# A change to a kernel

A Trainium2 kernel in raw Bass. Each change is traced through the code before it is run; then its result is given, and at the end why.

## The inputs

From the reference program:

~~~python
kernel_name = 'mk_sandwich_d1_jaxref_r8_d37a5f'
~~~

The reference program's inputs, by name, type and shape:

~~~text
L0_attn_x: float32 [1, 2048, 128]
L0_attn_Wq: float32 [128, 128]
L0_attn_bq: float32 [128]
L0_attn_Wk: float32 [128, 128]
L0_attn_bk: float32 [128]
L0_attn_Wv: float32 [128, 128]
L0_attn_bv: float32 [128]
L0_attn_Wo: float32 [128, 128]
L0_attn_bo: float32 [128]
L0_ffn_Wqkv: float32 [6, 128, 3072]
L0_ffn_q_scale: float32 [6, 64]
L0_ffn_k_scale: float32 [6, 64]
L0_ffn_Wo: float32 [6, 1024, 128]
L0_ffn_ln_g: float32 [6, 128]
L0_ffn_ln_b: float32 [6, 128]
L0_ffn_W1: float32 [6, 128, 682]
L0_ffn_b1: float32 [6, 682]
L0_ffn_W2: float32 [6, 341, 128]
L0_ffn_b2: float32 [6, 128]
~~~

## The kernel

This version passes the check below. Parts that the changes do not touch are left out, as marked.

~~~python
from contextlib import ExitStack
import numpy as np
import concourse.bass as bass
from concourse import mybir
F32 = mybir.dt.float32
BF16 = mybir.dt.bfloat16
ALU = mybir.AluOpType
ACT = mybir.ActivationFunctionType
AX = mybir.AxisListType
P = 128
T, C = 2048, 128
NT = T // P
EPS = 1e-5
H1, D1 = 16, 8
HG, NHG = 4, 4
NPAIR = 9
ROWS = NPAIR * D1
QC = 512
NQC = T // QC
SCALE1 = 1.0 / float(np.sqrt(np.float32(D1)))
L, H, DH, W = 6, 16, 64, 32
INNER = H * DH
FF = int(C * 4 * 2 / 3)
WPT = P // W
NTILE = L * NT
PHASES = 4
QK_SCALE = 8.0
NEG = -3.0e38
def constants():
    half = np.arange(0, DH, 2, dtype=np.float64)
    freq = 1.0 / 10000.0 ** (half / DH)
    base = (half + 0.4 * DH) / (1.4 * DH)
    p = np.arange(P)[:, None, None] + P * np.arange(PHASES)[:, None] - P * PHASES // 2
    ang = np.concatenate([p * freq, p * freq], -1)
    grow = base ** (p / (W // 2))
# ... lines 36 to 50 left out
    a = np.arange(W)
    now = np.where(a[None, :] > a[:, None], NEG, 0)
    before = np.where(a[None, :] < a[:, None], NEG, 0)
    pattern = np.zeros((P, 2 * W))
    pattern[:W] = np.concatenate([before, now], 1)
# ... lines 56 to 58 left out
    for m in range(P):
        row = m % W + (0 if m // W % 2 else W)
        select[row, :, m] = 1
    for m in range(W):
        select[W + m, 0, m], select[2 * W + m, 0, m] = 0, 1
    r = np.arange(P)
    tri_q = np.where(r[None, :] > r[:, None], NEG, 0)
    tri_k = np.zeros((P, QC))
    tri_k[:, :QC - P] = NEG
    tri_k[:, QC - P:] = np.where(r[:, None] > r[None, :], NEG, 0)
    f = lambda x: np.ascontiguousarray(x, dtype=np.float32)
    b = lambda x: np.ascontiguousarray((f(x).view(np.uint32) >> 16).astype(np.uint16))
    return {
        "c_rot": f(rot), "c_back": f(back), "c_centre": f(centre), "c_pattern": b(pattern),
        "c_select": b(select), "c_tri_q": b(tri_q), "c_tri_k": b(tri_k),
# ... lines 74 to 76 left out
LEAD = 70
CLOSE = 26
CHUNKS = ((0, 1), (1, 2), (2, 4))
def items_of(unit):
    pieces = [("max", unit, h, t, c) for t in range(4 * unit, 4 * unit + 4) for h in range(HG) for c in range(1 + (t >= NT // 2))]
    return pieces + [("turn", unit)]
def schedule():
    steps = [(qc, kt) for qc in range(NQC) for kt in range(QC // P * (qc + 1))]
# ... lines 85 to 90 left out
    def busy(engine, start, cost):
        clock[engine] = max(clock[engine], start) + cost
        return clock[engine]
    while score < HG * len(every) or part < len(items) or pv < len(every) or pending:
        can = []
        if score < HG * len(every):
            k, qc, kt = every[score // HG]
            if (k, qc) in unit_end:
                at = max(unit_end[k, qc], exp_end[score - 3] if score >= 3 else 0)
                can.append((max(at, clock["pe"]), 0 if clock["act"] < clock["pe"] + 60 else 3, "score"))
        if pv < len(every) and HG * (pv + 1) <= score and not (every[pv][2] == 0 and pending):
            at = exp_end[HG * (pv + 1) - 1]
            if every[pv][2] == 0 and pv:
                at = max(at, pv_end[-1] + 250)
            can.append((max(at, clock["pe"]), 1 if pv + 2 <= score // HG else 2, "pv"))
        if pending:
            can.append((max(pending[0][0], clock["pe"]), 0, "out"))
        if part < len(items) and items[part][0] in stack_end:
            k, kind, unit, *i = items[part]
            at = max(stack_end[k], part_end[part - 2] if part >= 2 else 0)
            if kind == "turn":
                at = max(at, part_end[part - 1] + 50)
            late = maxed < scored + HG * LEAD
            can.append((max(at, clock["pe"]), (0 if late else 2) if clock["dve"] < clock["pe"] + 100 else 4, "part"))
        begin, _, what = min(can, key=lambda c: (max(c[0], clock["pe"] + 8), c[1], c[2]))
        if what == "score":
# ... lines 117 to 120 left out
            if s >= 2:
                end = max(end, pv_end[s - 2] if len(pv_end) > s - 2 else 0)
            exp_end.append(busy("act", end + 15, 10 + 13 * width))
            order.append((k, "score", s % len(steps), score % HG))
# ... lines 125 to 135 left out
        elif what == "out":
            _, k, qc = pending.pop(0)
            busy("dve", busy("pe", begin, 55) + 10, 90)
            order.append((k, "out", qc))
        else:
            k, kind, unit, *i = items[part]
            if kind == "max":
                width = min(8, i[1] + 1 - 8 * i[2])
                part_end.append(busy("dve", busy("pe", begin, 6 * width + 8) + 10, 18 + 13 * width))
                maxed += width
            else:
                part_end.append(busy("dve", busy("pe", begin, 20) + 10, 130))
                unit_end[k, unit] = part_end[-1] + 500
            order.append(items[part])
            part += 1
    after = [(CLOSE, "yT", 0)]
# ... lines 152 to 155 left out
    for s, what, c in sorted(after, key=lambda i: (i[0], i[1] != "xT", i[2])):
        at = next((n for n, i in enumerate(order) if i == (NHG - 1, "score", s, 0)), len(order) - 1)
        order.insert(at, (NHG - 1, what, c))
    order += [(NHG - 1, what, NQC - 1) for what in ("yT", "z", "xT")]
    return steps, order
def build(nc, a, out):
    steps, order = schedule()
    NS = len(steps)
    index = {i: n for n, i in enumerate(i for u in range(NQC) for i in items_of(u))}
    NPC = len(index)
    nc.disable_value_cache = True
    with ExitStack() as ctx:
        def sb(name, shape, dt=F32):
            return ctx.enter_context(nc.sbuf_tensor(name, shape, dt))
        def sem(name):
            return ctx.enter_context(nc.semaphore(name))
        bank = ctx.enter_context(nc.psum_tensor("bank", [P, 8, 512], F32))
        qk_parts = nc.dram_tensor("qk_parts", (2, 3, P, T), BF16, kind="Internal").ap()
        max_parts = nc.dram_tensor("max_parts", (NHG * NQC, 3, HG * 4, P), BF16, kind="Internal").ap()
        x = sb("x", [P, NT, C])
        kept = sb("kept", [P, NT, C])
        ident = sb("ident", [P, P])
        identb = sb("identb", [P, P], BF16)
        stat = sb("stat", [P, 6, NT])
# ... lines 180 to 191 left out
        centre = sb("centre", [P, P])
        mean = sb("mean", [P, 1])
        one = sb("one", [P, 1])
        pattern = sb("pattern", [P, 2 * W], BF16)
# ... lines 196 to 199 left out
        def part(*shape, dt=F32):
            size = int(np.prod(shape)) // (2 if dt == BF16 else 1)
            v = arena[:, used[0]:used[0] + size]
            used[0] += size
            assert used[0] <= 30976, used
            if dt != F32:
                v = v.bitcast(dt)
            if len(shape) == 1:
                return v
            names = "abcdef"[:len(shape)]
            return v.rearrange(f"p ({' '.join(names)}) -> p {' '.join(names)}",
                               **{n: d for n, d in zip(names[1:], shape[1:])})
        qst = part(2, HG, T, dt=BF16)
        kst = part(2, HG, T, dt=BF16)
        ring = part(8, QC)
        _ = part(QC, 4)
# ... lines 216 to 247 left out
        part(2)
        qT = part(8, P)
        kT = part(2, 8, W + P)
        vv = part(2, WPT, 8, DH)
        prob = part(8, 2, 2 * W)
        probT = part(8, P)
        att = part(8, 2, DH)
        attT = part(8, P)
# ... lines 256 to 291 left out
        k_passed = sem("k_passed")
        k_proj = sem("k_proj")
        k_rn = sem("k_rn")
        k_rot = sem("k_rot")
# ... lines 296 to 311 left out
        out_done = sem("out_done")
        pT_read = sem("pT_read")
        pT_ready = sem("pT_ready")
        parts_out = [sem(f"parts_out_{b}") for b in range(4)]
# ... lines 316 to 320 left out
        pv_done = sem("pv_done")
        pv_ready = sem("pv_ready")
        qT_read = sem("qT_read")
        qT_ready = sem("qT_ready")
        q_copied = sem("q_copied")
# ... lines 326 to 328 left out
        q_norm = sem("q_norm")
        q_proj = sem("q_proj")
        q_rn = sem("q_rn")
        q_rot = sem("q_rot")
# ... lines 333 to 344 left out
        s_max = sem("s_max")
        s_ready = sem("s_ready")
        s_rsum = sem("s_rsum")
        s_sub = sem("s_sub")
# ... lines 349 to 355 left out
        v_copied = sem("v_copied")
# ... lines 357 to 392 left out
        NCONST = 12
        NSTACK = 19
        block = ctx.enter_context(nc.Block())
        def weights_q(sp, l):
            sp.dma_start(wqk[:, 0:INNER], a["L0_ffn_Wqkv"][l, :, 0:INNER]).then_inc(wq_loaded, 16)
        def weights_k(sp, l):
            sp.dma_start(wqk[:, INNER:2 * INNER], a["L0_ffn_Wqkv"][l, :, INNER:2 * INNER]).then_inc(wk_loaded, 16)
        def weights_qk(sp, l):
            weights_q(sp, l)
            weights_k(sp, l)
        def weights_v(sp, l):
            sp.dma_start(wv[:, :], a["L0_ffn_Wqkv"][l, :, 2 * INNER:3 * INNER]).then_inc(wv_loaded, 16)
        def weights_o(sp, l):
            sp.dma_start(wo[:, :, :], a["L0_ffn_Wo"][l].rearrange("(k p) n -> p k n", p=P)).then_inc(wo_loaded, 16)
        def weights_1(sp, l):
            sp.dma_start(w1[:, :], a["L0_ffn_W1"][l]).then_inc(w1_loaded, 16)
        def weights_2(sp, l):
            sp.dma_start(w2[:, 0:2], a["L0_ffn_W2"][l, 0:2 * P].rearrange("(k p) n -> p k n", p=P)).then_inc(w2_loaded, 16)
            sp.dma_start(w2[0:FF - 2 * P, 2], a["L0_ffn_W2"][l, 2 * P:FF]).then_inc(w2_loaded, 16)
        def biases(sp):
            with nc.allow_non_contiguous_dma(reason="biases by partition, once"):
                for i in range(2):
                    for c in range(3):
                        m = min(P, FF - P * c)
                        src = a["L0_ffn_b1"][:, FF * i + P * c:FF * i + P * c + m].rearrange("l p -> p l")
                        sp.dma_start(b1[0:m, :, i, c], src).then_inc(bias_in, 16)
                sp.dma_start(b2[:, :], a["L0_ffn_b2"].rearrange("l c -> c l")).then_inc(bias_in, 16)
        def wait(eng, what, value):
            if not isinstance(value, int) or value > 0:
                eng.wait_ge(what, value)
        def on(n, lag):
            return not isinstance(n, int) or 0 <= n - lag < NTILE
        def at(t, l, lag):
            return (t - lag) % NT, l - (1 if t < lag else 0)
        def flat(eng, it):
            for n in range(NTILE + 4):
                it(n, n % NT, n // NT)
        def tab(l, t, s, cs):
            return table[:, t % PHASES, bass.ds(l, 1), s, cs, :]
        def turned_back(t):
            return t > 0 and t % PHASES == 0
        def passes(t, l):
            full = NT - NT // PHASES
            return full * l + sum(i % PHASES != 0 for i in range(t))
        def returns(t, l):
            full = NT // PHASES - 1
            return full * l + sum(turned_back(i) for i in range(t))
        def first_query(qc, kt):
            return P * max(0, kt - QC // P * qc) if qc else 0
        def stack(eng, g, slot, sides, lo, hi, done):
            for s in sides:
                dst = kst if s else qst
                for i in range(3):
                    for j in range(3):
                        r = (3 * i + j) * D1
                        part = qk_parts[s, j if s else i].rearrange("(g h d) t -> d g h t", g=NHG, h=HG)
                        eng.dma_start(dst[r:r + D1, bass.ds(slot, 1), :, lo:hi], part[:, bass.ds(g, 1), :, lo:hi]).then_inc(done, 16)
        def clear_maxima(eng, slot, done):
            eng.dma_start(qst[ROWS:ROWS + 3, bass.ds(slot, 1)],
                          a["c_zeros"].rearrange("r (s h t) -> r s h t", s=1, h=HG)).then_inc(done, 16)
        def ones_row(eng, slot, done):
            eng.dma_start(kst[ROWS:ROWS + 3, slot], a["c_ones"].rearrange("r (h t) -> r h t", h=HG)).then_inc(done, 16)
        @block.sync
        def _(sp):
# ... lines 457 to 463 left out
            def parts(b):
                cols = slice(QC * b, QC * b + QC)
                for s, p3 in ((0, parts_q), (1, parts_k)):
                    for i in range(3):
                        sp.wait_ge(parts_ready, 6 * b + 3 * s + i + 1)
                        sp.dma_start(qk_parts[s, i, :, cols], p3[i][:, cols]).then_inc(parts_out[b], 16)
            def maxima(g, slot, u):
                sp.wait_ge(mpart_ready, NQC * g + u + 1)
                unit = max_parts[bass.ds(NQC * g + u, 1)]
                sp.dma_start(unit.rearrange("g i m q -> m (g i) q"), mpart).then_inc(max_out, 16)
                sp.wait_ge(max_out, 16 * (NQC * g + u + 1))
                wait(sp, max_in, 16 * (NQC * g + u))
                sp.dma_start(qst[ROWS:ROWS + 3, bass.ds(slot, 1), :, QC * u:QC * u + QC],
                             unit.rearrange("g i (h t) q -> i g h (t q)", h=HG)).then_inc(max_in, 16)
# ... lines 478 to 495 left out
            def copied(n, m):
                par = n % 2
                wait(sp, v_read, 2 * n + m + 1)
                for odd in range(2):
                    r = DH * odd
                    sp.dma_start(vv[r:r + W, par, 2 * m], vv[r:r + W, par, 2 * m + 1]).then_inc(v_copied, 16)
                    if m == 0:
                        sp.dma_start(vv[r + W:r + 2 * W, par, 2], vv[r + W:r + 2 * W, par, 1]).then_inc(v_copied, 16)
            def passed(n):
                wait(sp, pv_ready, n)
                wait(sp, v_passed, 32 * n)
                for odd in range(2):
                    r = DH * odd + W
                    sp.dma_start(vv[r:r + W, 1 - n % 2, 0], vv[r:r + W, n % 2, 3]).then_inc(v_passed, 16)
            def ends_layer(m):
                return 0 <= m < NTILE and m % NT == NT - 1 and m // NT + 1 < L
            for n in range(NTILE + 3):
                if ends_layer(n):
                    sp.wait_ge(q_proj, n + 1)
                    weights_q(sp, n // NT + 1)
                if 1 <= n <= NTILE:
# ... lines 517 to 527 left out
                if ends_layer(n):
                    sp.wait_ge(k_proj, n + 1)
                    weights_k(sp, n // NT + 1)
                if ends_layer(n - 3):
# ... lines 532 to 540 left out
        def _(gp):
            gp.dma_start(ident[:, :], a["c_ident"]).then_inc(ident_in, 16)
            for dst, n in ((rot[:, :, :], "rot"), (back[:, :], "back"), (centre[:, :], "centre"), (mean[:, :], "mean"),
                           (pattern[:, :], "pattern"), (select[:, :, :], "select"),
                           (trik, "tri_k"), (triq, "tri_q")):
# ... lines 546 to 576 left out
            gp.wait_ge(oT_read, NHG * NQC)
            gp.memset(kT, 0.0).then_inc(tiles_clear, 1)
            gp.memset(vv, 0.0).then_inc(tiles_clear, 1)
            def it(n, t, l):
                def sine(s, copied, rotated, done):
                    gp.wait_ge(copied, n + 1)
                    wait(gp, rotated, n)
                    gp.tensor_tensor(rots[:, s], raw_qk[:, s], tab(l, t, s, 1).to_broadcast([P, H, DH]), ALU.mult).then_inc(done, 1)
# ... lines 585 to 588 left out
                if on(n, 0) and t % PHASES:
                    gp.wait_ge(kT_read, 2 * n)
                    wait(gp, s_ready, n - 1)
                    last = kT[:, 1 - t % 2, :, P:P + W]
                    gp.tensor_tensor(kT[:, t % 2, :, 0:W], last, one[:, :].unsqueeze(2).to_broadcast([P, 8, W]), ALU.mult).then_inc(k_passed, 1)
                if on(n, 0):
                    gp.wait_ge(k_copied, n + 1)
# ... lines 596 to 600 left out
        def _(act):
            def norm_sqrt(i):
                act.wait_ge(sumsq_ready, i + 1)
                act.activation(stat[:, 5, :], stat[:, 4, :], ACT.Sqrt).then_inc(sqrt_ready, 1)
# ... lines 605 to 619 left out
            def exps(k):
                for s, (qc, kt) in enumerate(steps):
                    lo = first_query(qc, kt)
                    for h in range(HG):
                        u = HG * s + h
                        act.wait_ge(score_ready, HG * NS * k + u + 1)
                        if h == 0:
                            act.wait_ge(pv_done, NS * k + (s - 1 if s >= 2 else 0))
                        act.activation(ring[:, u % 8, lo:QC], bank[:, 4 + u % 3, lo:QC], ACT.Exp,
                                       scale=SCALE1).then_inc(exp_done, 1)
# ... lines 630 to 632 left out
            def scale(i):
                c = slice(4 * (i // 2), 4 * (i // 2) + 4)
                act.wait_ge(mean_square, i + 1)
                act.activation(stat[:, 5, c], stat[:, 4, c], ACT.Ln).then_inc(mean_log, 1)
                act.wait_ge(mean_log, i + 1)
                act.activation(stat[:, 2, c], stat[:, 5, c], ACT.Exp, scale=-0.5).then_inc(scale_ready, 1)
# ... lines 639 to 644 left out
            def it(n, t, l):
                def copied(s, projected, sined, squared, done):
                    act.wait_ge(projected, n + 1)
                    wait(act, sined, n)
                    wait(act, squared, n)
                    act.activation(raw_qk[:, s].rearrange("p h d -> p (h d)"),
                                   bank[:, 2 * s:2 * s + 2, :].rearrange("p b n -> p (b n)"), ACT.Copy).then_inc(done, 1)
                def values(k, m):
                    act.wait_ge(v_proj, 2 * k + m + 1)
                    wait(act, pv_ready, k - 1)
                    wait(act, v_copied, 96 * (k - 1))
                    wait(act, v_passed, 32 * (k - 1))
                    act.activation(vv[:, (t + m) % 2, 2 * m + 1], bank[:, 7, :].rearrange("p (k d) -> p k d", k=8),
                                   ACT.Copy).then_inc(v_read, 1)
                def inverse_norm(s, summed, normed, floor, ln, done):
                    act.wait_ge(summed, n + 1)
                    act.activation(floored[:, s], ss[:, s], ACT.Relu, bias=below[:, 0:1]).then_inc(floor, 1)
                    act.wait_ge(floor, n + 1)
                    act.activation(logs[:, s], floored[:, s], ACT.Ln, bias=tiny[:, 0:1]).then_inc(ln, 1)
                    act.wait_ge(ln, n + 1)
                    wait(act, normed, n)
                    act.activation(rn[:, s], logs[:, s], ACT.Exp, scale=-0.5).then_inc(done, 1)
                def turned(b, src, dst, ready, value, done):
                    act.wait_ge(ready, value)
                    act.activation(dst, bank[:, src + b, :].rearrange("p (k t) -> p k t", k=4), ACT.Copy).then_inc(done, 1)
                if on(n, 0):
                    copied(0, q_proj, q_sin, q_sq, q_copied)
                if on(n, 3):
                    act.activation(fetch[:, 0:1], eps[:, 0:1], ACT.Gelu)
                    act.wait_ge(xg_ready, n - 2)
                    wait(act, a_ready, n - 3)
                    act.activation(xn2[:, :], xcg[:, :], ACT.Identity, bias=ln_b[:, bass.ds(at(t, l, 3)[1], 1)]).then_inc(ln_ready, 1)
                if on(n, 1):
                    values(n - 1, 1)
                    wait(act, s_ready, n - 2)
                    wait(act, k_passed, passes(*at(t, l, 1)))
                    turned(0, 2, kT[:, (t + 1) % 2, 0:4, W:W + P], kT_ready, 2 * (n - 1) + 2, kT_read)
                if on(n, 2):
                    wait(act, wo_ready, n - 2)
                    turned(0, 4, attT[:, 0:4, :], aT_ready, 2 * (n - 2) + 1, attT_read)
                if on(n, 1):
                    turned(1, 2, kT[:, (t + 1) % 2, 4:8, W:W + P], kT_ready, 2 * (n - 1) + 2, kT_read)
                if on(n, 2):
                    turned(1, 4, attT[:, 4:8, :], aT_ready, 2 * (n - 2) + 2, attT_read)
                if on(n, 3):
                    act.wait_ge(gate_ready, n - 2)
                    wait(act, hT_ready, 3 * (n - 3))
                    for c in range(3):
                        m = min(P, FF - P * c)
                        act.activation(gg[0:m, c, :], bank[0:m, 7, P * c:P * c + P], ACT.Gelu,
                                       bias=b1[0:m, bass.ds(at(t, l, 3)[1], 1), 1, c]).then_inc(gelu_ready, 1)
                act.add_instruction(mybir.InstLoadActFuncSet(name=nc.get_next_instruction_name(), act_func_set_id=6))
                if on(n, 0):
                    inverse_norm(0, q_ss, q_norm, q_floor, q_ln, q_rn)
                    copied(1, k_proj, k_sin, k_sq, k_copied)
                if on(n, 1):
                    act.wait_ge(s_sub, n)
                    act.activation(prob[:, :, :, :], prob[:, :, :, :], ACT.Exp).then_inc(s_exp, 1)
                if on(n, 0):
                    wait(act, s_ready, n)
                    turned(1, 0, qT[:, 4:8, :], qT_ready, 2 * n + 1, qT_read)
                    values(n, 0)
                if on(n, 2):
# ... lines 708 to 712 left out
                if on(n, 0):
                    turned(0, 0, qT[:, 0:4, :], qT_ready, 2 * n + 2, qT_read)
                if on(n, 1):
                    wait(act, pv_ready, n - 1)
                    turned(1, 4, probT[:, 4:8, :], pT_ready, 2 * (n - 1) + 2, pT_read)
                if on(n, 2):
                    act.wait_ge(var_ready, n - 1)
# ... lines 720 to 723 left out
                if on(n, 0) and turned_back(t):
                    act.wait_ge(back_ready, returns(t, l) + 1)
                    wait(act, s_ready, n - 1)
                    act.activation(kT[:, t % 2, :, 0:W], bank[:, 6, P:P + 8 * W].rearrange("p (k t) -> p k t", k=8),
                                   ACT.Copy).then_inc(back_read, 1)
                if on(n, 1):
                    turned(0, 4, probT[:, 0:4, :], pT_ready, 2 * (n - 1) + 2, pT_read)
                if on(n, 0):
                    inverse_norm(1, k_ss, k_norm, k_floor, k_ln, k_rn)
# ... lines 733 to 740 left out
        def _(pe):
            mm = pe.matmul
            pe.wait_ge(ident_in, 16)
            for t in range(NT):
                if t == 0:
                    pe.wait_ge(xn_ready, 1)
                last = pe.transpose(bank[:, t // 4, P * (t % 4):P * (t % 4) + P], xn[:, t, :], ident[:, :])
                if t % 4 == 3:
                    last.then_inc(xnT_ready, 1)
            pe.wait_ge(w_in_in, 128)
            for b in range(4):
                pe.wait_ge(xnT_read, b + 1)
                for s in range(2):
                    mm(bank[:, 4 - 4 * s + b, :], w_in[:, s, :], xnT[:, 512 * b:512 * b + 512],
                       start=True, stop=True).then_inc(qk_ready, 1)
            for t in range(NT):
                pe.wait_ge(qk_read, 2 * (t // 4) + 1)
                last = mm(bank[:, 4 + t // 4, P * (t % 4):P * (t % 4) + P], xnT[:, P * t:P * t + P], w_in[:, 2, :],
                          start=True, stop=True)
                if t % 4 == 3:
                    last.then_inc(v_ready, 1)
            def scores_for_max(g, slot, item):
# ... lines 763 to 769 left out
                if g == 0 and (h, t % 4, c) == (0, 0, 0):
                    for n, (first, _) in enumerate(CHUNKS):
                        if first == u:
                            pe.wait_ge(first_in[n], 16 * (18 + 2 * (n == 0)))
                wait(pe, piece_read, NPC * g + i - 1)
                keys = P * (t + 1)
                lo, hi = 1024 * c, min(keys, 1024 * (c + 1))
                for j in range(lo, hi, 512):
                    n = min(512, hi - j)
                    b = 2 * (i % 2) + (j - lo) // 512
                    diagonal = j + n == keys
                    last = mm(bank[:, b, 0:n], qst[:, bass.ds(slot, 1), h, P * t:P * t + P],
                              kst[:, bass.ds(slot, 1), h, j:j + n], start=True, stop=True)
                    if diagonal:
                        last = mm(bank[:, b, n - P:n], identb[:, :], triq, start=False, stop=True, skip_group_check=True)
                last.then_inc(piece_ready, 1)
            def turn_maxima(g, item):
                i = index[item]
                pe.wait_ge(negm_ready, NQC * g + item[1] + 1)
                pe.transpose(bank[0:HG * 4, 2 * (i % 2), 0:P], negm[:, 0:HG * 4], ident[:, :]).then_inc(piece_ready, 1)
            def scores(k, slot, s, h):
                qc, kt = steps[s]
                lo = first_query(qc, kt)
                if (kt, h) == (0, 0):
                    pe.wait_ge(max_in, 16 * (NQC * k + qc + 1))
                u = HG * s + h
                b = 4 + u % 3
                pe.wait_ge(exp_done, HG * NS * k + (u - 2 if u >= 3 else 0))
                r = kt - QC // P * qc
                last = mm(bank[:, b, lo:QC], kst[:, bass.ds(slot, 1), h, P * kt:P * kt + P],
                          qst[:, bass.ds(slot, 1), h, QC * qc + lo:QC * qc + QC], start=True, stop=True)
                if r >= 0:
                    hi = P * (r + 1)
                    last = mm(bank[:, b, lo:hi], identb[:, :], trik[:, QC - hi + lo:QC], start=False, stop=True,
                              skip_group_check=True)
                last.then_inc(score_ready, 1)
            def values(k, s):
                qc, kt = steps[s]
                lo = first_query(qc, kt)
                pe.wait_ge(exp_done, HG * NS * k + HG * (s + 1))
                if s == 0:
                    pe.wait_ge(vcur_ready, k + 1)
                if kt == 0:
                    pe.wait_ge(oT_read, NQC * k + qc)
                for h in range(HG):
                    last = mm(bank[32 * h:32 * h + D1 + 1, 7, lo:QC], vcur[:, kt, h, :], ring[:, (HG * s + h) % 8, lo:QC],
                              start=kt == 0, stop=True, skip_group_check=True)
                last.then_inc(pv_done, 1)
            def turn_output(k, qc):
                pe.wait_ge(o_read, NQC * k + qc + 1)
                for i in range(4):
                    last = pe.transpose(bank[:, 7, P * i:P * i + P], o_sb[:, P * i:P * i + P], ident[:, :])
                last.then_inc(oT_ready, 1)
            pe.wait_ge(identb_ready, 1)
            pe.wait_ge(vaug_ready, 5)
            pe.wait_ge(const_in, 16 * NCONST)
            for k, what, *i in order:
                if what == "score":
                    scores(k, k % 2, *i)
                elif what == "pv":
                    values(k, i[0])
                elif what == "out":
                    turn_output(k, i[0])
                elif what == "max":
                    scores_for_max(k, k % 2, (what, *i))
                elif what == "turn":
                    turn_maxima(k, (what, *i))
                elif what == "yT":
                    c = i[0]
                    if c == 0:
                        pe.wait_ge(piece_read, NHG * NPC)
                    pe.wait_ge(oT_read, NQC * k + c + 1)
                    wait(pe, yT_read, c)
                    for t in range(4):
                        last = pe.transpose(bank[:, 0, P * t:P * t + P], kept[:, 4 * c + t, :], ident[:, :])
                    last.then_inc(yT_ready, 1)
                elif what == "z":
                    c = i[0]
                    pe.wait_ge(yT_read, c + 1)
                    wait(pe, z_read, c)
                    for t in range(4):
                        last = mm(bank[:, 1, P * t:P * t + P], y1T[:, c % 2, P * t:P * t + P], w_in[:, 3, :],
                                  start=True, stop=True)
                    last.then_inc(z_ready, 1)
                elif what == "xT":
                    c = i[0]
                    pe.wait_ge(x_norm, 4 * c + 4)
                    wait(pe, resid_ready, 2 * c)
                    for t in range(4):
                        last = pe.transpose(bank[:, 2, P * t:P * t + P], x[:, 4 * c + t, :], ident[:, :])
                    last.then_inc(xT_ready, 1)
            pe.wait_ge(resid_ready, 8)
            pe.wait_ge(small_ready, 1)
            pe.wait_ge(tiles_clear, 2)
            pe.wait_ge(pattern_ready, 1)
            def it(n, t, l):
                own = slice(P * t, P * t + P)
                def project(s, b):
                    return mm(bank[:, 2 * s + b, :], resid[:, own], wqk[:, 1024 * s + 512 * b:1024 * s + 512 * b + 512],
                              start=True, stop=True)
                def turn(src, out, b, done):
                    for i in range(4 * b, 4 * b + 4):
                        last = pe.transpose(bank[:, out + b, P * (i % 4):P * (i % 4) + P],
                                            src[:, i].rearrange("p h d -> p (h d)"), ident[:, :])
                    last.then_inc(done, 1)
                def value_projection(tv, m):
                    wv2 = wv[:, :].rearrange("p (k h d) -> p k h d", h=2, d=DH)
                    keys = resid[:, P * tv + 2 * W * m:P * tv + 2 * W * m + 2 * W]
                    for odd in range(2):
                        last = mm(bank[DH * odd:DH * odd + DH, 7, :], keys, wv2[:, :, odd, :], start=True, stop=True)
                    last.then_inc(v_proj, 1)
                def project_output(half):
                    for i in range(4 * half, 4 * half + 4):
                        last = mm(bank[:, 2, 0:P], wo[:, i, :], attT[:, i, :], start=i == 0, stop=i == 7, skip_group_check=True)
                    return last
                def hidden(i, b, done):
                    for c in range(3):
                        m = min(P, FF - P * c)
                        last = mm(bank[0:m, b, P * c:P * c + P], w1[:, FF * i + P * c:FF * i + P * c + m], xn2[:, :],
                                  start=True, stop=True)
                    last.then_inc(done, 1)
                pairs = lambda v: v.rearrange("p (k h) d -> p k h d", h=2)
                if on(n, 0):
                    pe.wait_ge(wq_loaded, 16 * (l + 1))
                    wait(pe, x_done, 2 * (n - 15))
                    wait(pe, qT_read, 2 * n - 1)
                    project(0, 1)
                    wait(pe, qT_read, 2 * n)
                    project(0, 0).then_inc(q_proj, 1)
                if on(n, 3):
                    if on(n, 1) and turned_back((t - 1) % NT):
                        pe.wait_ge(back_read, returns(*at(t, l, 1)) + 1)
                    pe.wait_ge(rstd_ready, n - 2)
                    pe.transpose(bank[:, 6, 0:P], rstd.to_broadcast([P, P]), ident[:, :]).then_inc(rb_ready, 1)
                if on(n, 2):
                    pe.wait_ge(pT_read, 2 * (n - 1))
                    pe.wait_ge(v_copied, 96 * (n - 1))
                    wait(pe, v_passed, 32 * (n - 2))
                    mm(bank[:, 4, 0:1], ident[:, :], mean[:, :], start=True, stop=True)
                    for i in range(8):
                        for j in range(WPT):
                            for odd in range(2):
                                r = DH * odd
                                last = mm(bank[W * j:W * j + W, 4 + odd, DH * i:DH * i + DH], probT[r:r + DH, i, W * j:W * j + W],
                                          vv[r:r + DH, t % 2, j, i, :], start=True, stop=True)
                    last.then_inc(pv_ready, 1)
                if on(n, 1):
                    tv, lv = at(t, l, 1)
                    pe.wait_ge(wv_loaded, 16 * (lv + 1))
                    pe.wait_ge(v_read, 2 * (n - 1) + 1)
                    value_projection(tv, 1)
                    pe.wait_ge(k_norm, n)
                    turn(pairs(qkr[:, 1]), 2, 1, kT_ready)
                    turn(pairs(qkr[:, 1]), 2, 0, kT_ready)
                if on(n, 2):
                    pe.wait_ge(att_ready, n - 1)
                    turn(att, 4, 0, aT_ready)
                    turn(att, 4, 1, aT_ready)
                if on(n, 3):
                    pe.wait_ge(w1_loaded, 16 * (at(t, l, 3)[1] + 1))
                    pe.wait_ge(ln_ready, n - 2)
                    if on(n, 1):
                        pe.wait_ge(v_read, 2 * n)
                    hidden(1, 7, gate_ready)
                if on(n, 2):
                    pe.wait_ge(wo_loaded, 16 * (at(t, l, 2)[1] + 1))
                    if on(n, 1):
                        pe.wait_ge(kT_read, 2 * n - 1)
                    pe.wait_ge(attT_read, 2 * (n - 2) + 1)
                    project_output(0)
                if on(n, 3):
                    hidden(0, 6, a_ready)
                if on(n, 2):
                    pe.wait_ge(attT_read, 2 * (n - 1))
                    project_output(1).then_inc(wo_ready, 1)
                if on(n, 1):
                    ts, ls = at(t, l, 1)
                    pe.wait_ge(qT_read, 2 * n)
                    pe.wait_ge(kT_read, 2 * n)
                    if ts % PHASES:
                        pe.wait_ge(k_passed, passes(ts, ls) + 1)
                    elif turned_back(ts):
                        pe.wait_ge(back_read, returns(ts, ls) + 1)
                    for odd in range(2):
                        mm(bank[:, 4 + odd, :], select[:, 1 if ts else 0, :], pattern8[:, :, :], start=True, stop=True)
                    k5 = kT[:, ts % 2].rearrange("p k (w c) -> p k w c", c=W)
                    for i in range(8):
                        for j in range(WPT):
                            for odd in range(2):
                                r = DH * odd
                                keys = k5[r:r + DH, i, j:j + 2] if j % 2 else k5[r:r + DH, i, j + 1:j - 1 if j else None:-1]
                                last = mm(bank[W * j:W * j + W, 4 + odd, 2 * W * i:2 * W * i + 2 * W],
                                          qT[r:r + DH, i, W * j:W * j + W], keys,
                                          start=False, stop=True, skip_group_check=True)
                    last.then_inc(s_ready, 1)
                if on(n, 0):
                    pe.wait_ge(wk_loaded, 16 * (l + 1))
                    wait(pe, xm_ready, 2 * (n - 1))
                    project(1, 0)
                    project(1, 1).then_inc(k_proj, 1)
                if on(n, 3):
                    pe.wait_ge(hT_ready, 3 * (n - 2))
                    pe.wait_ge(w2_loaded, 32 * (at(t, l, 3)[1] + 1))
                    for c in range(3):
                        m = min(P, FF - P * c)
                        last = mm(bank[:, 6, 3 * P:4 * P], w2[0:m, c, :], hT[0:m, c, :], start=c == 0, stop=c == 2)
                    last.then_inc(w2_ready, 1)
                if on(n, 0):
                    pe.wait_ge(q_norm, n + 1)
                    turn(pairs(qkr[:, 0]), 0, 1, qT_ready)
                    pe.wait_ge(wv_loaded, 16 * (l + 1))
                    wait(pe, v_read, 2 * n)
                    wait(pe, gelu_ready, 3 * (n - 2))
                    value_projection(t, 0)
                    turn(pairs(qkr[:, 0]), 0, 0, qT_ready)
                if on(n, 2):
                    tk = at(t, l, 2)[0]
                    pe.wait_ge(xm_ready, 2 * (n - 1))
                    wait(pe, x_done, 2 * (n - 2))
                    mm(bank[:, 6, 0:P], centre[:, :], mid[:, P * tk:P * tk + P], start=True, stop=True).then_inc(xc_ready, 1)
                if on(n, 1):
                    pe.wait_ge(s_exp, n)
                    turn(prob, 4, 0, pT_ready)
                    turn(prob, 4, 1, pT_ready)
                if on(n, 2):
                    pe.wait_ge(xsq_ready, n - 1)
                    pe.wait_ge(xc_read, n - 1)
                if on(n, 0) and turned_back(t):
                    pe.wait_ge(kT_read, 2 * n)
                    mm(bank[:, 6, P:P + 8 * W], back[:, :], kT[:, 1 - t % 2, :, P:P + W], start=True, stop=True).then_inc(back_ready, 1)
                if on(n, 2):
                    mm(bank[:, 6, 3 * P:3 * P + 1], xsq[:, :], mean[:, :], start=True, stop=True).then_inc(var_ready, 1)
            flat(pe, it)
            pe.wait_ge(x_done, 2 * NTILE)
            for t in range(NT):
                for h in range(2):
                    r = 64 * h
                    last = pe.transpose(bank[:, 2 * h + t // 8, 64 * (t % 8):64 * (t % 8) + 64],
                                        resid[r:r + 64, P * t + h:P * t + h + P], ident[r:r + 64, r:r + 64])
                    if t % 8 == 7:
                        last.then_inc(last_ready, 1)
        @block.vector
        def _(ve):
            count = [0]
            def step(ins):
                count[0] += 1
                ins.then_inc(vec_step, 1)
                ve.wait_ge(vec_step, count[0])
            def over(s, n):
                return stat[:, s, :].unsqueeze(2).to_broadcast([P, NT, n])
            def norm(i, src, dst, work):
                step(ve.tensor_reduce(stat[:, 0, :], src, AX.X, ALU.add))
                step(ve.tensor_scalar(stat[:, 1, :], stat[:, 0, :], -1.0 / C, None, ALU.mult))
                step(ve.tensor_tensor(dst, src, over(1, C), ALU.add))
                step(ve.tensor_tensor(work, dst, dst, ALU.mult))
                step(ve.tensor_reduce(stat[:, 3, :], work, AX.X, ALU.add))
                ve.tensor_scalar(stat[:, 4, :], stat[:, 3, :], 1.0 / C, EPS, ALU.mult, ALU.add).then_inc(sumsq_ready, 1)
                ve.wait_ge(sqrt_ready, i + 1)
                step(ve.reciprocal(stat[:, 4, :], stat[:, 5, :]))
            ve.wait_ge(x_in, 16)
            norm(0, x[:, :, :], xn, raw_q.rearrange("p (t c) -> p t c", t=NT))
            ve.tensor_tensor(xn, xn, over(4, C), ALU.mult).then_inc(xn_ready, 1)
            ve.wait_ge(ident_in, 16)
            ve.tensor_copy(identb[:, :], ident[:, :]).then_inc(identb_ready, 1)
            step(ve.memset(vaug[:, :, :, D1:D1 + 1], 1.0))
            step(ve.memset(pmax, NEG))
            step(ve.memset(negm, 0.0))
            ve.wait_ge(const_in, 16 * NCONST)
            ve.tensor_copy(pattern8[:, :, :], pattern[:, :].unsqueeze(1).to_broadcast([P, 8, 2 * W])).then_inc(pattern_ready, 1)
            for b in range(4):
                cols = slice(QC * b, QC * b + QC)
                for s, raw, p3 in ((0, raw_q, parts_q), (1, raw_k, parts_k)):
                    ve.wait_ge(qk_read, 2 * b + s + 1)
                    for i in range(3):
                        ve.tensor_copy(p3[i][:, cols], raw[:, cols]).then_inc(parts_ready, 1)
                        if i < 2:
                            ve.wait_ge(parts_ready, 6 * b + 3 * s + i + 1)
                            step(ve.tensor_tensor(raw[:, cols], raw[:, cols], p3[i][:, cols], ALU.subtract))
            ve.wait_ge(w_in_in, 128)
            for b in range(4):
                ve.wait_ge(v_ready, b + 1)
                bias = b_vo[:, 0:1, :].rearrange("p o (h d) -> p o h d", h=H1).to_broadcast([P, 4, H1, D1])
                ve.tensor_tensor(vaug[:, 4 * b:4 * b + 4, :, 0:D1],
                                 bank[:, 4 + b, :].rearrange("p (t h d) -> p t h d", t=4, h=H1), bias, ALU.add).then_inc(vaug_ready, 1)
            ve.wait_ge(vaug_ready, 4)
            ve.memset(bank[:, 7, :], 0.0).then_inc(vaug_ready, 1)
            ve.wait_ge(vaug_ready, 5)
            def max_piece(g, item):
                _, u, h, t, c = item
                i = index[item]
                n = min(P * (t + 1) - 1024 * c, 1024)
                ve.wait_ge(piece_ready, NPC * g + i + 1)
                src = bank[:, 2 * (i % 2):2 * (i % 2) + 2, :].rearrange("p b n -> p (b n)")[:, 0:n]
                m = HG * 4 * u + 4 * h + t % 4
                ve.tensor_reduce(pmax[:, m, c:c + 1], src, AX.X, ALU.max).then_inc(piece_read, 1)
            def split_maxima(g, item):
# ... lines 1066 to 1071 left out
                ve.wait_ge(max_step, 4 * done + 1)
                ve.tensor_scalar(m, m, -1.0, None, ALU.mult).then_inc(negm_ready, 1)
                ve.wait_ge(piece_ready, NPC * g + i + 1)
                wait(ve, max_out, 16 * done)
# ... lines 1076 to 1085 left out
            def close(b):
                c = slice(4 * b, 4 * b + 4)
                each = lambda s: stat[:, s, c].unsqueeze(2).to_broadcast([P, 4, C])
                def chunk_norm(i, src, dst):
                    step(ve.tensor_reduce(stat[:, 0, c], src, AX.X, ALU.add))
                    step(ve.tensor_scalar(stat[:, 1, c], stat[:, 0, c], -1.0 / C, None, ALU.mult))
                    step(ve.tensor_tensor(dst, src, each(1), ALU.add))
                    step(ve.tensor_tensor(zsq[:, c], dst, dst, ALU.mult))
                    step(ve.tensor_reduce(stat[:, 3, c], zsq[:, c], AX.X, ALU.add))
                    ve.tensor_scalar(stat[:, 4, c], stat[:, 3, c], 1.0 / C, EPS, ALU.mult, ALU.add).then_inc(mean_square, 1)
                    ve.wait_ge(scale_ready, i + 1)
# ... lines 1097 to 1104 left out
                for t in range(4 * b, 4 * b + 4):
                    ve.tensor_scalar(x[:, t, :], x[:, t, :], stat[:, 2, t:t + 1], None, ALU.mult).then_inc(x_norm, 1)
            def group_values(k):
                ve.tensor_copy(vcur, vaug[:, :, bass.ds(HG * k, HG), :]).then_inc(vcur_ready, 1)
# ... lines 1109 to 1155 left out
            def by_head(v):
                return v.rearrange("p (h k) -> p h k", h=2)
            def it(n, t, l):
                def cosine(s, copied, turned, done):
                    ve.wait_ge(copied, n + 1)
                    wait(ve, turned, 2 * n)
                    ve.tensor_tensor(qkr[:, s], bank[:, 2 * s:2 * s + 2, :].rearrange("p b (h d) -> p (b h) d", d=DH),
                                     tab(l, t, s, 0).to_broadcast([P, H, DH]), ALU.mult).then_inc(done, 1)
                def sum_squares(s, squared, scaled, done):
                    ve.wait_ge(squared, n + 1)
                    wait(ve, scaled, n)
                    ve.tensor_reduce(ss[:, s], sq, AX.X, ALU.add).then_inc(done, 1)
                def rotated(s, cosined, sined, done):
                    ve.wait_ge(cosined, n + 1)
                    ve.wait_ge(sined, n + 1)
                    halves = lambda v: v.rearrange("p h (u f) -> p h u f", u=2)
                    ve.tensor_tensor(halves(qkr[:, s]), halves(qkr[:, s]), halves(rots[:, s])[:, :, ::-1, :], ALU.add).then_inc(done, 1)
                def normalised(k, s, rotated, scaled, done):
                    ve.wait_ge(rotated, k + 1)
                    ve.wait_ge(scaled, k + 1)
                    ve.tensor_tensor(qkr[:, s], qkr[:, s], rn[:, s].unsqueeze(2).to_broadcast([P, H, DH]), ALU.mult).then_inc(done, 1)
# ... lines 1177 to 1181 left out
                if on(n, 3):
                    ve.wait_ge(rb_ready, n - 2)
                    ve.wait_ge(xc_read, n - 2)
                    wait(ve, ln_ready, n - 3)
                    ve.scalar_tensor_tensor(out=xcg[:, :], in0=bank[:, 6, 0:P], scalar=ln_g[:, bass.ds(at(t, l, 3)[1], 1)], in1=xc[:, :],
                                            op0=ALU.mult, op1=ALU.mult).then_inc(xg_ready, 1)
                if on(n, 2):
                    ve.wait_ge(pv_ready, n - 1)
                    ve.wait_ge(s_rsum, n - 1)
                    wait(ve, aT_ready, 2 * (n - 2))
# ... lines 1192 to 1197 left out
                if on(n, 2):
                    c = P * at(t, l, 2)[0]
                    ve.wait_ge(wo_ready, n - 1)
                    for h in range(2):
                        r, o = 64 * h, c + h
                        ve.tensor_tensor(mid[r:r + 64, o:o + P], bank[r:r + 64, 2, 0:P], resid[r:r + 64, o:o + P], ALU.add).then_inc(xm_ready, 1)
                if on(n, 3):
                    ve.wait_ge(a_ready, n - 2)
                    wait(ve, w2_ready, n - 3)
                    for c in range(3):
                        m = min(P, FF - P * c)
                        ve.wait_ge(gelu_ready, 3 * (n - 3) + c + 1)
                        ve.scalar_tensor_tensor(out=hT[0:m, c, :], in0=bank[0:m, 6, P * c:P * c + P],
                                                scalar=b1[0:m, bass.ds(at(t, l, 3)[1], 1), 0, c], in1=gg[0:m, c, :],
                                                op0=ALU.add, op1=ALU.mult).then_inc(hT_ready, 1)
                if on(n, 0):
                    normalised(n, 0, q_rot, q_rn, q_norm)
                if on(n, 1):
                    ve.wait_ge(s_ready, n)
                    ve.tensor_reduce(by_head(smax), s4, AX.X, ALU.max).then_inc(s_max, 1)
                    ve.wait_ge(s_max, n)
                    wait(ve, pT_ready, 2 * (n - 1))
                    ve.tensor_tensor(p4, s4, by_head(smax).unsqueeze(3).to_broadcast([P, 2, 8, 2 * W]), ALU.subtract).then_inc(s_sub, 1)
                if on(n, 3):
                    tg, lg = at(t, l, 3)
                    ve.wait_ge(w2_ready, n - 2)
                    for h in range(2):
# ... lines 1225 to 1242 left out
_INS = ["L0_attn_x"] + [f"L0_attn_{k}{n}" for n in "qkvo" for k in "Wb"] + [
    f"L0_ffn_{n}" for n in ("Wqkv", "q_scale", "k_scale", "Wo", "ln_g", "ln_b", "W1", "b1", "W2", "b2")]
def kernel(**inputs):
    import concourse.bacc as bacc
    from concourse.bass_utils import run_bass_kernel_spmd
    nc = bacc.Bacc("TRN2", target_bir_lowering=False, num_devices=1)
    arrays, aps = {}, {}
    data = {n: np.ascontiguousarray(inputs[n]) for n in _INS} | constants()
    for name, v in data.items():
        arrays[f"in_{name}"] = v
        aps[name] = nc.dram_tensor(f"in_{name}", v.shape, mybir.dt.from_np(v.dtype), kind="ExternalInput").ap()
        if v.dtype == np.uint16:
            aps[name] = aps[name].bitcast(BF16)
    out = nc.dram_tensor("out_0", (1, T, C), F32, kind="ExternalOutput").ap()
    build(nc, aps, out)
    r = run_bass_kernel_spmd(nc, [arrays], core_ids=[0])
    return r.results[0]["out_0"]
~~~

## The check

Each version is built for the chip and then run in the instruction-level simulator with its race detector on. The run must end, and the outputs must be finite and agree with the reference within bounds. A version can fail by a data race, a semaphore race, a deadlock, NaN or inf, wrong values, a read of memory that it has not written, or a refusal by the build. The simulator fills memory that was never written with NaN and refuses most reads of bytes that still belong to an earlier tile.

## Change 1, to the kernel above

~~~diff
--- before.py
+++ after.py
@@ -889,30 +889,47 @@
                                   start=True, stop=True)
                     last.then_inc(done, 1)
                 pairs = lambda v: v.rearrange("p (k h) d -> p k h d", h=2)
+                def attend(first):
+                    for i in range(first, first + 4):
+                        for j in range(WPT):
+                            for odd in range(2):
+                                r = DH * odd
+                                last = mm(bank[W * j:W * j + W, 4 + odd, DH * i:DH * i + DH], probT[r:r + DH, i, W * j:W * j + W],
+                                          vv[r:r + DH, t % 2, j, i, :], start=True, stop=True)
+                    return last
+                def scores(first):
+                    ts = at(t, l, 1)[0]
+                    k5 = kT[:, ts % 2].rearrange("p k (w c) -> p k w c", c=W)
+                    for i in range(first, first + 4):
+                        for j in range(WPT):
+                            for odd in range(2):
+                                r = DH * odd
+                                keys = k5[r:r + DH, i, j:j + 2] if j % 2 else k5[r:r + DH, i, j + 1:j - 1 if j else None:-1]
+                                last = mm(bank[W * j:W * j + W, 4 + odd, 2 * W * i:2 * W * i + 2 * W],
+                                          qT[r:r + DH, i, W * j:W * j + W], keys,
+                                          start=False, stop=True, skip_group_check=True)
+                    return last
                 if on(n, 0):
                     pe.wait_ge(wq_loaded, 16 * (l + 1))
                     wait(pe, x_done, 2 * (n - 15))
                     wait(pe, qT_read, 2 * n - 1)
                     project(0, 1)
-                    wait(pe, qT_read, 2 * n)
-                    project(0, 0).then_inc(q_proj, 1)
                 if on(n, 3):
                     if on(n, 1) and turned_back((t - 1) % NT):
                         pe.wait_ge(back_read, returns(*at(t, l, 1)) + 1)
                     pe.wait_ge(rstd_ready, n - 2)
                     pe.transpose(bank[:, 6, 0:P], rstd.to_broadcast([P, P]), ident[:, :]).then_inc(rb_ready, 1)
                 if on(n, 2):
-                    pe.wait_ge(pT_read, 2 * (n - 1))
+                    pe.wait_ge(pT_read, 2 * (n - 1) - 1)
                     pe.wait_ge(v_copied, 96 * (n - 1))
                     wait(pe, v_passed, 32 * (n - 2))
-                    mm(bank[:, 4, 0:1], ident[:, :], mean[:, :], start=True, stop=True)
-                    for i in range(8):
-                        for j in range(WPT):
-                            for odd in range(2):
-                                r = DH * odd
-                                last = mm(bank[W * j:W * j + W, 4 + odd, DH * i:DH * i + DH], probT[r:r + DH, i, W * j:W * j + W],
-                                          vv[r:r + DH, t % 2, j, i, :], start=True, stop=True)
-                    last.then_inc(pv_ready, 1)
+                    attend(4)
+                if on(n, 0):
+                    wait(pe, qT_read, 2 * n)
+                    project(0, 0).then_inc(q_proj, 1)
+                if on(n, 2):
+                    pe.wait_ge(pT_read, 2 * (n - 1))
+                    attend(0).then_inc(pv_ready, 1)
                 if on(n, 1):
                     tv, lv = at(t, l, 1)
                     pe.wait_ge(wv_loaded, 16 * (lv + 1))
@@ -952,21 +969,15 @@
                         pe.wait_ge(back_read, returns(ts, ls) + 1)
                     for odd in range(2):
                         mm(bank[:, 4 + odd, :], select[:, 1 if ts else 0, :], pattern8[:, :, :], start=True, stop=True)
-                    k5 = kT[:, ts % 2].rearrange("p k (w c) -> p k w c", c=W)
-                    for i in range(8):
-                        for j in range(WPT):
-                            for odd in range(2):
-                                r = DH * odd
-                                keys = k5[r:r + DH, i, j:j + 2] if j % 2 else k5[r:r + DH, i, j + 1:j - 1 if j else None:-1]
-                                last = mm(bank[W * j:W * j + W, 4 + odd, 2 * W * i:2 * W * i + 2 * W],
-                                          qT[r:r + DH, i, W * j:W * j + W], keys,
-                                          start=False, stop=True, skip_group_check=True)
-                    last.then_inc(s_ready, 1)
+                    scores(0)
                 if on(n, 0):
                     pe.wait_ge(wk_loaded, 16 * (l + 1))
+                    project(1, 1)
+                if on(n, 1):
+                    scores(4).then_inc(s_ready, 1)
+                if on(n, 0):
                     wait(pe, xm_ready, 2 * (n - 1))
-                    project(1, 0)
-                    project(1, 1).then_inc(k_proj, 1)
+                    project(1, 0).then_inc(k_proj, 1)
                 if on(n, 3):
                     pe.wait_ge(hT_ready, 3 * (n - 2))
                     pe.wait_ge(w2_loaded, 32 * (at(t, l, 3)[1] + 1))
~~~

### Trace

1. The diff, hunk by hunk.
 - New helper `attend(first)`: four pairs of heads, writing banks 4 and 5, columns DH*i, from `probT` and `vv`.
 - New helper `scores(first)`: four pairs, writing banks 4 and 5, columns 64*i, from `qT` and `kT`.
 - `project(0, 0)` (bank 0, `q_proj`) moves behind the `rstd` transpose and `attend(4)`. The `qT_read` wait of 2n moves with it.
 - The value product is split. `attend(4)` follows `wait_ge(pT_read, 2 * (n - 1) - 1)`; `attend(0)` follows the full count and carries `pv_ready`. The one-column matmul into bank 4 is gone.
 - The score product is split around `project(1, 1)` (bank 3). `project(1, 0)` (bank 2) now comes last and carries `k_proj`; the `xm_ready` wait sits between the two projections.

2. Names. Is the outer `scores(k, slot, s, h)` damaged by the new `scores(first)`? The new one is local to `it`, and the outer one is called only in the loop over `order`, outside `it`. `attend` reads `t` from the enclosing `it`, as the old body did. `scores` takes ts = at(t, l, 1)[0], the same value as before. No clash.

3. `project(0, 0)` and its wait. Bank 0 is last read by ACT `turned(0, 0, qT[:, 0:4, :], ...)` of tile n-1, the second `qT_read` increment, count 2n. The moved line still waits 2n before writing. `project(0, 1)` writes bank 1, read by `turned(1, 0, ...)`, count 2n-1. Could the later `q_proj` close a cycle? What now precedes it is `rstd_ready` n-2, `back_read`, `pT_read` 2(n-1)-1, `v_copied` and `v_passed`. The printed ACT increments for `pT_read` and `back_read` belong to ACT's trip n-1, ahead of `copied(0, q_proj, ...)` of trip n. The `vv` copies for tile n-2 follow `v_read` of that same trip. No cycle shows.

4. Which half of `probT` does the first count cover? In trip n-1, ACT issues `turned(1, 4, probT[:, 4:8, :], pT_ready, ..., pT_read)` and then, further down, `turned(0, 4, probT[:, 0:4, :], ...)`. At PE trip n=2 (tile 0) the wait is 1, so `probT[:, 4:8]` of tile 0 is written. At n=50 it is 97, the first increment of tile 48. At n=97 it is 191, the first of tile 95. The operand of `attend(4)`, i = 4..7, is therefore complete.

5. What about its destination? `attend(4)` writes `bank[W * j:W * j + W, 4 + odd, DH * i:DH * i + DH]`. For i = 4..7 the columns are 256 to 511, and odd takes both 0 and 1, so both bank 4 and bank 5 are written. The split by i is a split by columns, while the transposes are split by bank: `turn(prob, 4, 0, pT_ready)` puts pairs 0..3 in bank 4 and `turn(prob, 4, 1, pT_ready)` puts pairs 4..7 in bank 5.
 - Bank 5 was read by `turned(1, 4, ...)`, covered by the first count.
 - Bank 4 is read by `turned(0, 4, ...)` through `bank[:, src + b, :]`, all 512 columns and all partitions. That read increments to 2(n-1), which is not awaited before `attend(4)`.

6. Does another PE wait order that bank 4 read before `attend(4)`? Take n=2; the ACT read in question belongs to ACT trip 1.
 - `wait(pe, qT_read, 3)`: the first `qT_read` of tile 1, issued by ACT in trip 1 before both `probT` copies. It does not cover.
 - The rstd branch needs on(n, 3), false at n=2. Later, its `back_read` increment precedes `turned(0, 4, ...)` on ACT. The maker of `rstd_ready` is left out; at n=2 it plays no part.
 - `v_copied` 96 follows `v_read` 2, from `values(0, 1)` at the head of ACT trip 1. `v_passed` at count 0 is skipped.
 - `x_done` 2(n-15) is skipped at n=2; `wq_loaded` 16 is long met.
 - In PE trip 1 the last waits are `s_exp` 1 and those before it. They precede the `pT_ready` increments on which the read itself depends, so they cannot follow it.
 Hence after `pT_read` reaches 1, ACT may still be reading bank 4 while PE writes columns 256..511 of it. The overlap is in bytes as well as in the bank. The Trainium skill's page "PSUM — Partial Sum Buffer" states that TensorE writing and ScalarE reading one bank and quadrant at once is a collision with wrong reads; matmul completion order gives nothing here, since the engines differ.

7. Does the pattern repeat? At n=50 the awaited value is 97 and the bank 4 read of tile 48 completes at 98. It is unordered in the same way unless the left-out `rstd` lines add an edge, and trip 2 does not depend on them.

8. The removed one-column matmul. It wrote bank 4 column 0 before the products. The products use `start=True` and cover all 512 columns of banks 4 and 5 over all four quadrants, so no sum rests on it.

9. `has_written` in the split scores. `select`/`pattern8` with `start=True` sets every column of banks 4 and 5; `scores(0)` and `scores(4)` then add with `start=False`. Between them only `project(1, 1)` writes, in bank 3, whose cleared region is its own bank. The sums stand. VectorE reads `s4` only after `s_ready` n, which is on the last matmul of `scores(4)`.

10. Banks 3 and 2. `project(1, 1)` overwrites bank 3, last read by `turned(1, 2, ...)`; `kT_read` 2n is awaited earlier in the trip. Bank 2 holds `project_output`, read by VectorE before `xm_ready`; 2(n-1) is awaited before `project(1, 0)`. `k_proj` is on the last projection, and PE matmuls complete in order. At n=16 `wk_loaded` 32 needs `k_proj` 16, from trip 15. It does not need `s_ready` 16.

11. `probT` overwrite: ACT waits `pv_ready` n-1 before writing it for tile n-1, and that increment is on `attend(0)`, issued after `attend(4)`. This is held.

12. Weighing. The only fault found is step 6: PE's write of bank 4 against ACT's read of the same bank, with no ordering edge at trip 2. Any altered probabilities would be a consequence of it. The race detector should report it first; wrong values are the lesser alternative. A failure by data race is forecast.

Verdict before the run: it fails with a data race (chance of passing: 3 in 100).

### Result

The version failed with a data race.

~~~text
PsumBankConflict: PSUM bank conflict (core 0): PE WRITE(bank) and the earlier Activation READ(bank) both use PSUM bank 4, partitions 0-31, and nothing orders them: the earlier instruction is Activation instruction #721 and engine PE is only synchronized with Activation instructions through #720.
Prior Instruction I-4525 : ACT Activation wait:S[pT_ready]>=2 out=[dt.float32@arena_set+20996:[[30976, 128], [1, 512]]] in=[dt.float32@bank_set+2048:[[4096, 128], [1, 512]], 0, 1, 0] func=ActivationFunctionType.Copy  update:S[pT_read]++1
Current Instruction I-15751 :  PE Matmult wait:S[v_copied]>=96 out=[dt.float32@bank_set+2304:[[4096, 32], [1, 64]]] in=[dt.float32@arena_set+16132:[[30976, 64], [1, 64]], dt.float32@arena_set+21508:[[30976, 64], [1, 32]]] start_tensor_calc=True stop_tensor_calc=True tile_size=(64, 32) tile_position=(0, 0) 
~~~

## Trying a fix

Step 5 named the overlap and step 6 the missing edge: Activation #721 reads bank 4 until pT_read 2, while PE knows only #720. A repair can supply 2 * (n - 1) before attend(4); splitting by odd would still need all of probT.

~~~diff
--- before.py
+++ after.py
@@ -921,5 +921,5 @@
                     pe.transpose(bank[:, 6, 0:P], rstd.to_broadcast([P, P]), ident[:, :]).then_inc(rb_ready, 1)
                 if on(n, 2):
-                    pe.wait_ge(pT_read, 2 * (n - 1) - 1)
+                    pe.wait_ge(pT_read, 2 * (n - 1))
                     pe.wait_ge(v_copied, 96 * (n - 1))
                     wait(pe, v_passed, 32 * (n - 2))
~~~

The full count orders both ACT reads, of banks 5 and 4, before the first product. Both increments come from ACT trip n-1, before its wait for q_proj n+1, so holding project(0, 0) behind them closes no cycle. The later equal wait is harmless, and both split products stay. Risks are a wait in the left-out lines that needs the later q_proj, and the removed one-column matmul; both seem small. Chance of passing: 88 in 100.

The patched version passed the check.

The pass confirms that the full count cures the race: bank 4 is read before any product writes it. The patched version was not run on a chip. Given up is the overlap of `attend(4)` with the lower `probT` copy; the second `pT_read` wait now adds nothing. The bank 5 products of pairs 4..7 could keep the half count if issued first, with the full wait before the bank 4 ones; that order is untested. The removed one-column matmul was not tested alone.

## Why change 1 failed

The deciding rule is in the Trainium skill's PSUM page: TensorE writing and ScalarE reading one bank and quadrant at once collide, with wrong reads. A count that makes an operand ready frees only the banks whose reads it covers. Before the change, the full `pT_read` count stood ahead of every product. The columns overlap too, so a product that writes them before the copy has read them also gives the copy wrong data, even where the two accesses do not meet in time (not run on a chip).

The trace in hindsight. Steps 5 and 6 decided it and hold: the product splits by columns, the copies by bank, and no PE wait ahead of `attend(4)` at n=2 covers the bank 4 read. The patched version keeps the split products, the split scores and the moved projections, so the simulator accepts what steps 3, 9 and 10 argue for that version; a chip was not run. Whether the left-out `rstd` lines of step 7 order the later trips in the failing version stays open, since its run stopped at the first conflict.

To carry over. When a wait is lowered to a half count because only half of an operand is needed, check also which PSUM banks the early matmuls write and whether the copy behind the missing increment still reads one of them.
